# A change to a kernel

A Trainium2 kernel in raw Bass. Each change is traced through the code before it is run; then its result is given, and at the end why.

## The inputs

From the reference program:

~~~python
kernel_name = 'mk_sandwich_d2_jaxref_r8_517e64'
~~~

The reference program's inputs, by name, type and shape:

~~~text
L0_attn_x: float32 [4, 1024, 128]
L0_attn_Wq: float32 [128, 128]
L0_attn_bq: float32 [128]
L0_attn_Wk: float32 [128, 128]
L0_attn_bk: float32 [128]
L0_attn_Wv: float32 [128, 128]
L0_attn_bv: float32 [128]
L0_attn_Wo: float32 [128, 128]
L0_attn_bo: float32 [128]
L0_ffn_Wg: float32 [16, 128]
L0_ffn_W1: float32 [16, 128, 128]
L0_ffn_W2: float32 [16, 64, 128]
L0_ffn_Ws1: float32 [128, 256]
L0_ffn_Ws2: float32 [128, 128]
L1_attn_norm_w: float32 [128]
L1_attn_skip_w: float32 [256, 128]
L1_attn_in_w: float32 [256, 128]
L1_attn_conv_w: float32 [256, 1, 4]
L1_attn_conv_b: float32 [256]
L1_attn_Wd1: float32 [64, 256]
L1_attn_Wd2_w: float32 [256, 64]
L1_attn_Wd2_b: float32 [256]
L1_attn_WB: float32 [16, 256]
L1_attn_WC: float32 [16, 256]
L1_attn_A_log: float32 [256, 16]
L1_attn_W_D: float32 [256]
L1_attn_out_w: float32 [128, 256]
L1_ffn_gate_w: float32 [8, 128]
L1_ffn_w1: float32 [8, 341, 128]
L1_ffn_w2: float32 [8, 341, 128]
L1_ffn_w3: float32 [8, 128, 341]
~~~

## The kernel

This version passes the check below. Parts that the changes do not touch are left out, as marked.

~~~python
from contextlib import ExitStack
import concourse.bass as bass
from concourse import mybir
ALU = mybir.AluOpType
ACT = mybir.ActivationFunctionType
F32 = mybir.dt.float32
BF16 = mybir.dt.bfloat16
F32R = mybir.dt.float32r
AX_X = mybir.AxisListType.X
P = 128
TILES = 32
BATCHES = 4
TB = 8
GT = 4
GROUPS = 8
GW = GT * P
EPS = 1e-5
HEADS, HD = 16, 8
E0, H0 = 16, 64
PAIRS = E0 // 2
BLK0 = PAIRS + 1
E1, H1 = 8, 341
NCH = 3
BLK1 = E1 * NCH
BLKS, EXPERTS, ROWS = (BLK0, BLK1), (E0, E1), (PAIRS, E1)
ROUTING = 20
PIECE = 3
N = 16
DD = 64
TAPS = 4
ARENA = 27800
def wait(eng, sem, value):
    if isinstance(value, int) and value <= 0:
        return
    eng.wait_ge(sem, value)
def wait_alone(eng, carrier, *pairs):
    for sem, value in pairs:
        wait(eng, sem, value)
    carrier()
def pipeline(eng, slots, peel, emit, longest=2):
    for b in range(peel):
        emit(b, lambda s, lag, b=b: b * slots + s >= lag)
    with eng.Fori(peel, BATCHES) as b:
        emit(b, lambda s, lag: True)
    emit(BATCHES, lambda s, lag: s < lag)
    if longest > slots:
        emit(BATCHES + 1, lambda s, lag: s + slots < lag)
def program(nc, A, out, stages=4):
    with ExitStack() as ctx:
        def sb(name, shape, dt=F32):
            return ctx.enter_context(nc.sbuf_tensor(name, shape, dt))
        def sem(name):
            return ctx.enter_context(nc.semaphore(name))
        X = sb("X", [P, TILES, P])
        MV = sb("MV", [P, TILES, 2])
        RS = sb("RS", [P, TILES])
        ident = sb("ident", [P, P])
# ... lines 58 to 75 left out
        wbc = sb("wbc", [P, 2, P])
        pick = sb("pick", [P, 2 * N])
        pickb = sb("pickb", [P, 2 * N], BF16)
        alog = sb("alog", [P, 2, N])
        aneg = sb("aneg", [P, 2, N])
        wdd = sb("wdd", [P, 2])
        wout = sb("wout", [P, 2, P])
        wg1 = sb("wg1", [P, E1])
        pickm = sb("pickm", [P, E0])
        pickmb = sb("pickmb", [P, E0], BF16)
        identb = sb("identb", [P, P], BF16)
        ys = sb("ys", [P, 2, GT, P])
        tmp = sb("tmp", [P, GT, P])
# ... lines 89 to 98 left out
        zs = sb("zs", [P, GT, P])
        def in_place(*tensors):
            with ExitStack() as scope:
                return [scope.enter_context(nc.sbuf_tensor(*t)) for t in tensors]
# ... lines 103 to 123 left out
        BUF = (moe_buffers(0), moe_buffers(1))
        used = [0]
        def carve(*shape):
            n = 1
            for d in shape:
                n *= d
            ap = arena[:, used[0]:used[0] + n]
            used[0] += n
            assert used[0] <= ARENA, used[0]
            names = "abcde"[:len(shape)]
            if len(shape) == 1:
                return ap
            return ap.rearrange("p (" + " ".join(names) + ") -> p " + " ".join(names),
                                **{names[k]: shape[k] for k in range(1, len(shape))})
# ... lines 138 to 154 left out
        mxs = carve(2, 2, GW)
        msk = carve(2, 2, GW)
        md1 = carve(GW)
        mxb = carve(2, GW)
        mab = carve(2, GW)
        mw = carve(2, GW)
        mq = mw
        mdl = carve(2, 2, GW)
# ... lines 163 to 165 left out
        mBs = carve(2, GW)
        mdB = carve(2, 2, GW)
        mdec = carve(4, 2, GW)
        mh = carve(2, 2, GW)
        mhc = carve(N, 2)
        mP = carve(2, 2, GW)
        my = carve(2, GW)
        myg = my
        mr = carve(2, TILES)
        PS = ctx.enter_context(nc.psum_tensor("PS", [P, 8, 512], F32))
        def bank(k, n=512, p=P):
            return PS[0:p, k, 0:n]
        def bank_tiles(k, w=P):
            return PS[:, k, 0:GT * w].rearrange("p (t w) -> p t w", w=w)
        s_x = [sem(f"s_x{b}") for b in range(BATCHES)]
# ... lines 181 to 184 left out
        ep = sem("ep")
        pool_const = sem("pool_const")
        ATT = {n: sem(f"a_{n}") for n in (
# ... lines 188 to 190 left out
        F = [{n: sem(f"f{m}_{n}") for n in (
# ... lines 192 to 197 left out
        MAM = {n: sem(f"m_{n}") for n in (
            "scale_step", "ln_ready", "ln_transposed", "lnT_copied", "in_proj_ready", "in_proj_copied",
            "carry_ready", "conv_step", "skip_ready", "skip_silu_ready", "x_silu_ready", "d1_ready", "d1_copied",
            "bc_ready", "bc_copied", "bc_rest_ready", "bc_part_ready", "d2_ready", "d2_copied", "abs_ready", "exp_ready", "one_plus_exp_ready",
            "log_ready", "correction_ready", "delta_partly_ready", "delta_ready", "delta_x_ready", "b_spread",
            "b_copied", "c_spread", "delta_x_b_ready", "decay_ready", "half_scanned", "state_c_ready",
            "state_added", "y_ready", "gated_ready", "out_proj_ready", "residual_ready", "a_ready", "state_kept")}
        EPN = 4
        def group(T, g):
            return T[:, bass.ds(GT * g, GT)]
        def xt(i):
            return X[:, bass.ds(i, 1), :].rearrange("p a d -> p (a d)")
        def mean(i):
            return MV[:, bass.ds(i, 1), 0:1].rearrange("p a c -> p (a c)")
        def wide(ap, n):
            return ap.rearrange("p (t o) -> p t o", o=1).to_broadcast([P, GT, n])
        carriers = [0, 0]
        def pool_carrier():
            k = carriers[0] = (carriers[0] + 1) % 8
            nc.gpsimd.tensor_tensor(carried[:, k:k + 1], one[:, 0:1], one[:, 0:1], ALU.mult)
        def dve_carrier():
            k = carriers[1] = (carriers[1] + 1) % 8
            nc.vector.memset(carried[:, 8 + k:9 + k], 0.0)
        def pool_x_rstd(pool, st, g):
            n = GROUPS * st + g + 1
            wait(pool, x_stats, n)
            pool.tensor_tensor(vx[:, :], mvx[:, :, 1], eps[:, :], ALU.add).then_inc(vx_ok, 1)
            pool.tensor_copy(group(MV, g), mvx[:, :, :])
            wait_alone(pool, pool_carrier, (vx_ok, n))
            pool.tensor_tensor(group(RS, g), vx[:, :], mhalf[:, :], ALU.pow).then_inc(x_rstd, 1)
        def pool_y_rstd(pool, st, g):
            n = GROUPS * st + g + 1
            wait(pool, y_stats, n)
            pool.tensor_tensor(vy[:, :], mvy[:, :, 1], eps[:, :], ALU.add).then_inc(vy_ok, 1)
            wait(pool, vy_ok, n)
            pool.tensor_tensor(rsy[:, :], vy[:, :], mhalf[:, :], ALU.pow).then_inc(y_rstd, 1)
        def ep_count(st, g, c):
            per = EPN if st < stages - 1 else EPN - 1
            return EPN * GROUPS * st + per * g + c
        def stage_begins(eng, st):
            if st:
                eng.wait_ge(ep, ep_count(st - 1, GROUPS, 0))
        def dve_y_stats(dve, st, g, par):
            wait(dve, ys_ok, GROUPS * st + g + 1)
            wait(dve, y_stats, GROUPS * st + g)
            for t in range(GT):
                i = dve.bn_stats(bny[:, t, :], ys[:, par, t, :])
            i.then_inc(ep, 1)
            wait_alone(dve, dve_carrier, (ep, ep_count(st, g, 1)))
            for t in range(GT):
                i = dve.bn_aggr(mvy[:, t, :], bny[:, t, :])
            i.then_inc(y_stats, 1)
        def dve_x_update(dve, st, g, par):
            wait(dve, y_rstd, GROUPS * st + g + 1)
            for t in range(GT):
                i = dve.tensor_scalar(tmp[:, t, :], ys[:, par, t, :], mvy[:, t, 0:1], rsy[:, t:t + 1],
                                      ALU.subtract, ALU.mult)
            i.then_inc(ep, 1)
            wait(dve, ep, ep_count(st, g, 2))
            dve.tensor_tensor(group(X, g), group(X, g), tmp[:, :, :], ALU.add).then_inc(ep, 1)
        def dve_new_stats(dve, st, g):
            if st < stages - 1:
                dve_x_stats(dve, g, ep, ep_count(st, g, 4), GROUPS * (st + 1) + g, (ep, ep_count(st, g, 3)))
        def dve_x_stats(dve, g, s, n, rstd_before, *before):
            wait_alone(dve, dve_carrier, (x_stats, rstd_before), *before)
            for t in range(GT):
                i = dve.bn_stats(bnx[:, t, :], xt(GT * g + t))
            i.then_inc(s, 1)
            wait_alone(dve, dve_carrier, (s, n), (x_rstd, rstd_before))
            for t in range(GT):
                i = dve.bn_aggr(mvx[:, t, :], bnx[:, t, :])
            i.then_inc(x_stats, 1)
        def dve_ln(dve, dst, i):
            return dve.tensor_scalar(dst, xt(i), mean(i), RS[:, bass.ds(i, 1)], ALU.subtract, ALU.mult)
# ... lines 272 to 278 left out
        def const_wait(eng, st):
            eng.wait_ge(s_c[st], 16 * len(consts[st]))
        def full(t):
            return t[tuple(slice(None) for _ in t.shape)]
# ... lines 283 to 301 left out
        def _(pool):
# ... lines 303 to 329 left out
            def moe(st, m):
                f, B, buf = F[m], BLKS[m], BUF[m]
                def emit(b, ok):
                    for s in range(2):
                        g = 2 * b + s
                        for k in range(B):
                            if ok(s, 1):
                                kk, par = B * (g - 1) + k, (B * (s - 1) + k) % 2
                                wait(pool, f["product_ready"], kk + 1)
                                wait(pool, f["low_ready"], kk - 1)
                                j = k if m == 0 else k // NCH
                                if j < ROWS[m]:
                                    wait(pool, f["row_copied"], ROWS[m] * (g - 1) + j + 1)
                                    w = buf["cwB"][:, j % 2, :]
                                else:
                                    w = one[:, 0:1].to_broadcast([P, GW])
                                pool.tensor_tensor(buf["weighted"][:, par, :], buf["product"][:, par, :], w,
                                                   ALU.mult).then_inc(f["weighted_ready"], 1)
                            if ok(s, 0) and k == 3:
                                wait(pool, f["lnT_copied"], g + 1)
                                wait(pool, f["up_gate_ready"], B * (g - 1))
                                pool.tensor_tensor(buf["z"][:, s % 2, 1, :], buf["zf"][:, :],
                                                   buf["z"][:, s % 2, 0, :].bitcast(F32), ALU.subtract).then_inc(f["low_ln_ready"], 1)
                            if ok(s, 2) and k == 6:
                                pool_y_rstd(pool, st, g - 2)
                            if ok(s, 3) and k == 1 and st < stages - 1:
                                pool_x_rstd(pool, st + 1, g - 3)
                stage_begins(pool, st)
                pipeline(pool, 2, 2, emit, longest=3)
            def mamba_scales():
                pool.wait_ge(x_rstd, GROUPS * 3)
                step = MAM["scale_step"]
                pool.tensor_tensor(mr[:, 0, :], RS[:, :], RS[:, :], ALU.mult).then_inc(step, 1)
                pool.wait_ge(step, 1)
                pool.tensor_tensor(mr[:, 1, :], mr[:, 0, :], MV[:, :, 1], ALU.mult).then_inc(step, 1)
                pool.wait_ge(step, 2)
                pool.tensor_tensor(mr[:, 0, :], mr[:, 1, :], eps[:, 0:1].to_broadcast([P, TILES]), ALU.add).then_inc(step, 1)
                pool.wait_ge(step, 3)
                pool.tensor_tensor(mr[:, 1, :], mr[:, 0, :], mhalf[:, 0:1].to_broadcast([P, TILES]), ALU.pow).then_inc(step, 1)
                pool.wait_ge(step, 4)
                pool.tensor_tensor(mr[:, 0, :], mr[:, 1, :], RS[:, :], ALU.mult).then_inc(step, 1)
            def mamba_prep(s, g, n):
                if n == 1:
                    wait_alone(pool, pool_carrier, (MAM["conv_step"], 6 * g))
                    if s == 0:
                        pool.memset(mxin[:, :, 0:TAPS - 1], 0.0).then_inc(MAM["carry_ready"], 1)
                    else:
                        pool.tensor_copy(mxin[:, :, 0:TAPS - 1], mxin[:, :, GW:GW + TAPS - 1]).then_inc(MAM["carry_ready"], 1)
                if n == 13:
                    wait(pool, MAM["delta_ready"], g + 1)
                    pool.tensor_tensor(mdx[:, s % 2], mdl[:, s % 2], mxs[:, s % 2], ALU.mult).then_inc(MAM["delta_x_ready"], 1)
            def pool_dB(g, par, n):
                kk = N * g + n
                if n == 0:
                    wait(pool, MAM["delta_x_ready"], g + 1)
                wait(pool, MAM["b_copied"], kk + 1)
                wait(pool, MAM["half_scanned"], 2 * (kk - 1))
                pool.tensor_tensor(mdB[:, n % 2], mdx[:, par],
                                   mBs[:, n % 2, :].rearrange("p (o t) -> p o t", o=1).to_broadcast([P, 2, GW]),
                                   ALU.mult).then_inc(MAM["delta_x_b_ready"], 1)
            def keep_state(b, n):
                wait(pool, MAM["half_scanned"], 2 * (N * 2 * b + n + 1))
                pool.tensor_tensor(mhc[:, n, :], mh[:, n % 2, :, GW - 1], one[:, :], ALU.mult).then_inc(MAM["state_kept"], 1)
            def mamba_post(s, g, n):
                if n == 7:
                    pool_y_rstd(pool, 2, g)
                if n == 11 and stages > 3:
                    pool_x_rstd(pool, 3, g)
# ... lines 398 to 419 left out
                pool.tensor_scalar(aneg[:, :, :], aneg[:, :, :], -1.0, None, ALU.mult).then_inc(MAM["a_ready"], 1)
# ... lines 421 to 424 left out
        def _(act):
# ... lines 426 to 454 left out
            def moe(st, m):
                f, B, R, buf = F[m], BLKS[m], ROWS[m], BUF[m]
                def copy_weights(g, par):
                    wait(act, f["weights_transposed"], g + 1)
                    wait(act, f["row_ready"], R * (g - 1))
                    act.activation(buf["cwT"][0:96, par, :], bank(1, GW, 96), ACT.Copy).then_inc(f["weights_copied"], 1)
                def copy_row(g, k, j):
                    wait(act, f["row_ready"], R * g + j + 1)
                    wait(act, f["weighted_ready"], B * g + k - 1 if m == 0 else B * g + k - NCH)
                    act.activation(buf["cwB"][:, j % 2, :], bank(6), ACT.Copy).then_inc(f["row_copied"], 1)
                def prep(s, g, k):
# ... lines 466 to 472 left out
                    if k == (3, 5)[m]:
                        E = EXPERTS[m]
# ... lines 475 to 478 left out
                def post(s, g, k):
                    if k == 3:
                        wait(act, f["block_added"], B * (g + 1))
                        wait(act, f["y_transposed"], g)
                        act.activation(buf["yT"][:, :], bank(7), ACT.Copy).then_inc(f["yT_copied"], 1)
                    if k == 5:
                        wait(act, f["y_transposed"], g + 1)
                        wait(act, ep, ep_count(st, g - 2, 2))
                        act.activation(ys[:, s % 2], bank_tiles(0), ACT.Copy).then_inc(ys_ok, 1)
                def high(kk, par, at):
                    wait(act, f["weighted_ready"], kk + 1)
                    wait(act, f["block_added"], kk - 2)
                    act.activation(buf["a"][:, at, 0, :], buf["weighted"][:, par, :], ACT.Copy).then_inc(f["high_ready"], 1)
# ... lines 492 to 521 left out
            def mamba_decay(g, par, n):
                for h in range(2):
                    wait(act, MAM["delta_ready"], g + 1)
                    wait(act, MAM["half_scanned"], 2 * (N * g + n) - 7 + h)
                    act.activation(mdec[:, n % 4, h, :], mdl[:, par, h, :], ACT.Exp,
                                   scale=aneg[:, h, n:n + 1]).then_inc(MAM["decay_ready"], 1)
            def mamba_B(g, n):
                kk = N * g + n
                wait(act, MAM["b_spread"], kk + 1)
                wait(act, MAM["delta_x_b_ready"], kk - 1)
                act.activation(mBs[:, n % 2, :], bank(3 + 2 * (n % 2)), ACT.Copy).then_inc(MAM["b_copied"], 1)
            def mamba_prep(s, g, n):
                if n == 2:
                    wait(act, MAM["ln_transposed"], g + 1)
                    wait(act, MAM["skip_ready"], 2 * g)
                    act.activation(mxn, bank(6), ACT.Copy, scale=nw[:, 0:1]).then_inc(MAM["lnT_copied"], 1)
                if n in (4, 5):
                    h = n - 4
                    wait(act, MAM["in_proj_ready"], 2 * g + h + 1)
                    wait(act, MAM["carry_ready"], g + 1)
                    act.activation(mxin[:, h, TAPS - 1:TAPS - 1 + GW], bank(6 + h), ACT.Copy)
                    act.activation(mu[:, h, :], bank(6 + h), ACT.Identity, bias=cb[:, h:h + 1],
                                   scale=taps[:, h, TAPS - 1:TAPS]).then_inc(MAM["in_proj_copied"], 1)
                if n == 6:
                    wait(act, MAM["gated_ready"], g - 1)
                    for h in range(2):
                        wait(act, MAM["skip_ready"], 2 * g + h + 1)
                        act.activation(msk[:, s % 2, h, :], bank(6 + h), ACT.Silu).then_inc(MAM["skip_silu_ready"], 1)
                    wait(act, MAM["conv_step"], 6 * g + 6)
                    wait(act, MAM["y_ready"], g - 1)
                    act.activation(mxs[:, s % 2], mu[:, :, :], ACT.Silu).then_inc(MAM["x_silu_ready"], 1)
                if n == 8:
                    wait(act, MAM["d1_ready"], g + 1)
                    wait(act, MAM["d2_ready"], 2 * g)
                    act.activation(md1[0:DD, :], bank(7, GW, DD), ACT.Copy).then_inc(MAM["d1_copied"], 1)
                    wait(act, MAM["bc_ready"], g + 1)
                    wait(act, MAM["bc_part_ready"], 2 * g)
                    wait(act, MAM["state_c_ready"], N * (g - 1))
                    act.activation(mbc[:, :], bank(6), ACT.Copy)
                    act.activation(mparts[:, s % 2, :], bank(6), ACT.Copy).then_inc(MAM["bc_copied"], 1)
                if n == 10:
                    wait(act, MAM["delta_ready"], g)
                    for h in range(2):
                        wait(act, MAM["d2_ready"], 2 * g + h + 1)
                        act.activation(mxb[:, h, :], bank(6 + h), ACT.Identity, bias=bd2[:, h:h + 1]).then_inc(MAM["d2_copied"], 1)
                if n in (10, 12):
                    c, low = (0, 64) if n == 10 else (1, 96)
                    wait(act, MAM["bc_rest_ready"], 2 * g + c + 1)
                    act.activation(mparts[low:P, s % 2, :], mbc[low:P, :], ACT.Copy).then_inc(MAM["bc_part_ready"], 1)
                if n == 10:
                    wait(act, MAM["d2_copied"], 2 * g + 2)
                    act.activation(mab[:, :, :], mxb[:, :, :], ACT.Abs).then_inc(MAM["abs_ready"], 1)
                if n == 11:
                    wait(act, MAM["abs_ready"], g + 1)
                    act.activation(mab[:, :, :], mab[:, :, :], ACT.Exp, scale=-1.0).then_inc(MAM["exp_ready"], 1)
                    wait(act, MAM["exp_ready"], g + 1)
                    act.activation(mw[:, :, :], mab[:, :, :], ACT.Copy, bias=1.0).then_inc(MAM["one_plus_exp_ready"], 1)
                    act.activation(PS[:, 6:8, :], mab[:, :, :], ACT.Ln, bias=one[:, 0:1]).then_inc(MAM["log_ready"], 1)
            def mamba(b, ok):
                for s in range(2):
                    g = 2 * b + s
                    for n in range(N):
                        if ok(s, 1):
                            if n == 0:
                                mamba_decay(g - 1, (s - 1) % 2, 0)
                            if n < N - 1:
                                mamba_B(g - 1, n + 1)
                            for k in (1, 2) if n == 0 else (n + 2,) if n + 2 < N else ():
                                mamba_decay(g - 1, (s - 1) % 2, k)
                        if ok(s, 0):
                            mamba_prep(s, g, n)
                            if n == N - 1:
                                mamba_B(g, 0)
            if stages > 1:
                moe(1, 0)
            if stages > 2:
                const_wait(act, 2)
                act.activation(pickb[:, :], pick[:, :], ACT.Copy)
                act.activation(aneg[:, :, :], alog[:, :, :], ACT.Exp).then_inc(MAM["a_ready"], 1)
                stage_begins(act, 2)
                act.wait_ge(MAM["a_ready"], 2)
                pipeline(act, 2, 2, mamba)
            if stages > 3:
                moe(3, 1)
        @block.vector
        def _(dve):
            def dve_first_stats(g):
                dve.wait_ge(s_x[g // 2], 16)
                dve_x_stats(dve, g, ATT["x_read"], g + 1, g)
            dve_first_stats(0)
            dve_first_stats(1)
            def attention(b, ok):
                for s in range(TB):
                    q = s % 2
                    if ok(s, 0):
                        i = TB * b + s
                        if s % GT == 0:
                            wait(dve, x_rstd, (TB // GT) * b + s // GT + 1)
                        wait(dve, ATT["ln_transposed"], i - 1)
                        dve_ln(dve, az[:, q, :], i).then_inc(ATT["ln_ready"], 1)
                    if ok(s, 1):
                        i = TB * b + s - 1
# ... lines 624 to 626 left out
                        dve.scalar_tensor_tensor(aphi[:, 1 - q, :], bank(1, 2 * P), 0.0, aex[:, 1 - q, :],
                                                 ALU.max, ALU.add).then_inc(ATT["feature_ready"], 1)
                    if ok(s, 2):
                        i = TB * b + s - 2
# ... lines 631 to 665 left out
                def v(ap):
                    return ap[:, :, 0:E]
                def cwp(i):
                    return buf["cwp"][:, :, 32 * i:32 * i + E]
# ... lines 670 to 675 left out
                def step(i):
                    i.then_inc(f["routing_step"], 1)
                    c[0] += 1
                    wait(dve, f["routing_step"], R * g + c[0])
                def largest(sel, j):
                    step(dve.tensor_reduce(r_m, sel, AX_X, ALU.max))
                    step(dve.tensor_tensor(eq, sel, wide(r_m, E), ALU.is_ge))
                    step(dve.tensor_tensor(eq, eq, rank, ALU.mult))
                    step(dve.tensor_reduce(r_m, eq, AX_X, ALU.max))
                    step(dve.tensor_tensor(oh[j], rank, wide(r_m, E), ALU.is_equal))
# ... lines 686 to 717 left out
            def moe(st, m):
                f, B, buf = F[m], BLKS[m], BUF[m]
                part_at = ({2: 0, 4: 1, 5: 2, 7: 3}, {3: 0, 7: 1, 9: 2, 11: 3})[m]
                def low(kk, par, at):
                    wait(dve, f["high_ready"], kk + 1)
                    wait(dve, f["block_added"], kk - 2)
                    dve.tensor_tensor(buf["a"][:, at, 1, :], buf["weighted"][:, par, :],
                                      buf["a"][:, at, 0, :].bitcast(F32), ALU.subtract).then_inc(f["low_ready"], 1)
                def emit(b, ok):
                    for s in range(2):
                        g = 2 * b + s
                        for k in range(B):
                            kk, par = B * (g - 1) + k, (B * (s - 1) + k) % 2
                            if ok(s, 1):
                                wait(dve, f["silu_ready"], kk + 1)
                                wait(dve, f["weighted_ready"], kk - 1)
                                dve.tensor_tensor(buf["product"][:, par, :], bank(2 + par), buf["silu"][:, par, :],
                                                  ALU.mult).then_inc(f["product_ready"], 1)
                            if ok(s, 1) and k > 0 or ok(s, 2) and k == 0:
                                low(kk - 1, 1 - par, (k - 1) % 3)
                            if ok(s, 0) and k == 0:
                                wait(dve, x_rstd, GROUPS * st + g + 1)
                                wait(dve, f["ln_transposed"], g)
                                for t in range(GT):
                                    i = dve_ln(dve, zs[:, t, :], GT * g + t)
                                i.then_inc(f["ln_ready"], 1)
                            if ok(s, 0) and k in part_at:
                                routing(m, s, g, part_at[k])
                            if ok(s, 2) and k == 6:
                                dve_y_stats(dve, st, g - 2, s % 2)
                            if ok(s, 3) and k == 0:
                                dve_x_update(dve, st, g - 3, (s - 1) % 2)
                            if ok(s, 3) and k == 1:
                                dve_new_stats(dve, st, g - 3)
                stage_begins(dve, st)
                const_wait(dve, st)
                dve.memset(buf["cwp"][:, :, :], 0.0)
                if m == 0:
                    dve.tensor_copy(pickmb[:, :], pickm[:, :])
                    dve.tensor_copy(identb[:, :], ident[:, :])
                    dve.tensor_copy(buf["wide"][:, :, :],
                                    pickm[:, :].rearrange("p (e u) -> p e u", u=1).to_broadcast([P, E0, H0]))
                dve.memset(carried[:, 15:16], 0.0).then_inc(f["constants_ready"], 1)
                dve.wait_ge(f["constants_ready"], 1)
                for c in range(B // PIECE):
                    piece = slice(PIECE * c, PIECE * c + PIECE)
                    dve.wait_ge(f["high_weights_ready"], c + 1)
                    dve.tensor_tensor(buf["w"][:, 1, piece], wm[m][:, piece], buf["w"][:, 0, piece].bitcast(F32),
                                      ALU.subtract).then_inc(f["low_weights_ready"], 1)
                pipeline(dve, 2, 2, emit, longest=3)
            def mamba_prep(s, g, n):
                if n == 0:
                    wait(dve, MAM["ln_transposed"], g)
                    for t in range(GT):
                        i = dve.tensor_scalar(zs[:, t, :], xt(GT * g + t), mean(GT * g + t), mr[:, 0, bass.ds(GT * g + t, 1)],
                                              ALU.subtract, ALU.mult)
                    i.then_inc(MAM["ln_ready"], 1)
                if n in (4, 5):
                    h = n - 4
                    wait(dve, MAM["in_proj_copied"], 2 * g + h + 1)
                    for k in range(TAPS - 1):
                        dve.scalar_tensor_tensor(mu[:, h, :], mxin[:, h, k:k + GW], taps[:, h, k:k + 1], mu[:, h, :],
                                                 ALU.mult, ALU.add).then_inc(MAM["conv_step"], 1)
                        if k < TAPS - 2:
                            wait(dve, MAM["conv_step"], 6 * g + 3 * h + k + 1)
                if n in (9, 11):
                    c, low = (0, 64) if n == 9 else (1, 96)
                    wait(dve, MAM["bc_copied"], g + 1)
                    if n == 11:
                        wait(dve, MAM["bc_part_ready"], 2 * g + 1)
                    dve.tensor_tensor(mbc[low:P, :], mbc[low:P, :], mparts[low:P, s % 2, :], ALU.subtract)\
                       .then_inc(MAM["bc_rest_ready"], 1)
                if n == 11:
                    wait(dve, MAM["one_plus_exp_ready"], g + 1)
                    dve.scalar_tensor_tensor(mq[:, :, :], mw[:, :, :], -1.0, mab[:, :, :], ALU.add, ALU.subtract)\
                       .then_inc(MAM["correction_ready"], 1)
                if n == 12:
                    wait(dve, MAM["log_ready"], g + 1)
                    dve.scalar_tensor_tensor(mxb[:, :, :], mxb[:, :, :], 0.0, PS[:, 6:8, :], ALU.max, ALU.add)\
                       .then_inc(MAM["delta_partly_ready"], 1)
                    wait(dve, MAM["delta_partly_ready"], g + 1)
                    wait(dve, MAM["correction_ready"], g + 1)
                    wait(dve, MAM["decay_ready"], 2 * N * (g - 1))
                    dve.tensor_tensor(mdl[:, s % 2], mxb[:, :, :], mq[:, :, :], ALU.subtract).then_inc(MAM["delta_ready"], 1)
            def mamba_post(s, g, n):
                if n == 0:
                    wait(dve, MAM["state_added"], N * g + N)
                    wait(dve, MAM["out_proj_ready"], g)
                    for h in range(2):
                        i = dve.scalar_tensor_tensor(my[:, h, :], mxs[:, s % 2, h, :], wdd[:, h:h + 1], bank(h),
                                                     ALU.mult, ALU.add)
                    i.then_inc(MAM["y_ready"], 1)
                    wait(dve, MAM["y_ready"], g + 1)
                    dve.tensor_tensor(myg[:, :, :], my[:, :, :], msk[:, s % 2], ALU.mult).then_inc(MAM["gated_ready"], 1)
                if n == 2:
                    wait(dve, ep, ep_count(2, g - 1, 2))
                    for t in range(GT):
                        i = dve_ln(dve, ys[:, s % 2, t, :], GT * g + t)
                    i.then_inc(MAM["residual_ready"], 1)
                if n == 3:
                    wait(dve, MAM["residual_ready"], g + 1)
                    wait(dve, MAM["out_proj_ready"], g + 1)
                    dve.tensor_tensor(ys[:, s % 2], bank_tiles(7), ys[:, s % 2], ALU.add).then_inc(ys_ok, 1)
                if n == 6:
                    dve_y_stats(dve, 2, g, s % 2)
                if n == 8:
                    dve_x_update(dve, 2, g, s % 2)
                if n == 10:
                    dve_new_stats(dve, 2, g)
            def mamba(b, ok):
                for s in range(2):
                    g = 2 * b + s
                    for n in range(N):
                        if ok(s, 1):
# ... lines 832 to 834 left out
                            if s == 1:
                                wait(dve, MAM["state_kept"], N * b + n - 1)
                            elif n == 0:
                                wait(dve, MAM["state_kept"], N * b)
                            for h in range(2):
                                wait(dve, MAM["decay_ready"], 2 * kk + h + 1)
                                first = 0.0 if s == 1 else mhc[:, n, h:h + 1]
                                dve.tensor_tensor_scan(mh[:, n % 2, h, :], mdec[:, n % 4, h, :], mdB[:, n % 2, h, :], first,
                                                       ALU.mult, ALU.add).then_inc(MAM["half_scanned"], 1)
                            wait(dve, MAM["half_scanned"], 2 * kk + 2)
                            wait(dve, MAM["c_spread"], kk + 1)
                            wait(dve, MAM["state_added"], kk - 1)
                            dve.tensor_tensor(mP[:, n % 2], mh[:, n % 2],
                                              bank(2 + 2 * (n % 2)).rearrange("p (o t) -> p o t", o=1).to_broadcast([P, 2, GW]),
                                              ALU.mult).then_inc(MAM["state_c_ready"], 1)
                        if ok(s, 2):
                            mamba_post(s, g - 2, n)
                        if ok(s, 0):
                            mamba_prep(s, g, n)
            if stages > 1:
                moe(1, 0)
            if stages > 2:
                stage_begins(dve, 2)
                dve.wait_ge(MAM["scale_step"], 5)
                const_wait(dve, 2)
                pipeline(dve, 2, 2, mamba)
            if stages > 3:
                moe(3, 1)
        @block.tensor
        def _(pe):
            mm = pe.matmul
            def attention(b, ok):
                for s in range(TB):
                    q = s % 2
                    if ok(s, 2):
# ... lines 870 to 881 left out
                        mm(bank(5, P), aphi[:, q, P:2 * P], av[:, q, :], start=(s == 2), stop=True,
                           skip_group_check=True).then_inc(ATT["state_added"], 1)
                    if ok(s, 0):
                        i = TB * b + s
                        wait(pe, ATT["ln_ready"], i + 1)
                        wait(pe, ATT["lnT_copied"], i)
                        wait(pe, ATT["oT_copied"], i - 3)
# ... lines 889 to 921 left out
            def transpose_zs(f, g, k):
                wait(pe, f["ln_ready"], g + 1)
                wait(pe, f["lnT_copied"], g)
                for t in range(GT):
                    r = pe.transpose(PS[:, k, t * P:t * P + P], zs[:, t, :], ident[:, :])
                r.then_inc(f["ln_transposed"], 1)
            def split_product(out, w, x, start, stop):
                mm(out, w[:, 0], x[:, 0], start=start, stop=False)
                mm(out, w[:, 1], x[:, 0], start=False, stop=False)
                return mm(out, w[:, 0], x[:, 1], start=False, stop=stop)
            def moe(st, m):
                f, B, R, buf = F[m], BLKS[m], ROWS[m], BUF[m]
                def transpose_weights(g):
                    wait(pe, f["weights_ready"], g + 1)
                    for t in range(GT):
                        r = mm(PS[0:96, 1, t * P:t * P + P], buf["cwp"][:, t, :], identb[:, :], start=True, stop=True)
                    r.then_inc(f["weights_transposed"], 1)
                def spread_weights(s, g, j):
                    if j == 0:
                        wait(pe, f["weights_copied"], g + 1)
                    wait(pe, f["row_copied"], R * g + j)
                    if m == 0:
                        w = buf["wide"][0:96, 2 * j:2 * j + 2, :].rearrange("p e u -> p (e u)")
                    else:
                        w = pickmb[0:96, j:j + 1].to_broadcast([96, P])
                    mm(bank(6), w, buf["cwT"][0:96, (s - 1) % 2, :], start=True, stop=True).then_inc(f["row_ready"], 1)
# ... lines 948 to 961 left out
                def post(s, g, k, prep):
                    if k == 4:
                        wait(pe, f["yT_copied"], g + 1)
                        wait(pe, f["lnT_copied"], g + 3 if prep else GROUPS)
                        for t in range(GT):
                            r = pe.transpose(PS[:, 0, t * P:t * P + P], buf["yT"][:, t * P:t * P + P], ident[:, :])
                        r.then_inc(f["y_transposed"], 1)
                def down(kk, k, g):
                    wait(pe, f["low_ready"], kk + 1)
                    if k == 0:
                        wait(pe, f["yT_copied"], g)
                    split_product(bank(7), buf["w"][:, :, k, 2, :], buf["a"][:, k % 3],
                                  start=(k == 0), stop=(k == B - 1)).then_inc(f["block_added"], 1)
# ... lines 975 to 1008 left out
            def row(k, par, j):
                return mm(bank(k), pickb[:, j:j + 1].to_broadcast([P, P]), mparts[:, par, :], start=True, stop=True)
            def mamba_B(g, par, n):
                kk = N * g + n
                if n == 0:
                    wait(pe, MAM["bc_part_ready"], 2 * g + 2)
                wait(pe, MAM["b_copied"], kk - 1)
                row(3 + 2 * (n % 2), par, n).then_inc(MAM["b_spread"], 1)
            def add_state(g, n):
                kk = N * g + n
                wait(pe, MAM["state_c_ready"], kk + 1)
                if n == 0:
                    wait(pe, MAM["y_ready"], g)
                for h in range(2):
                    r = mm(bank(h), ident[:, :], mP[:, n % 2, h, :], start=(n == 0), stop=(n == N - 1))
                r.then_inc(MAM["state_added"], 1)
            def mamba_prep(s, g, n):
                par = s % 2
                if n == 1:
                    wait(pe, MAM["delta_partly_ready"], g)
                    transpose_zs(MAM, g, 6)
                if n in (3, 4):
                    h = n - 3
                    wait(pe, MAM["lnT_copied"], g + 1)
                    if h == 1:
                        wait(pe, ys_ok, GROUPS * 2 + g - 1)
                    mm(bank(6 + h), win[:, h * P:h * P + P], mxn, start=True, stop=True).then_inc(MAM["in_proj_ready"], 1)
                if n == 5:
                    for h in range(2):
                        wait(pe, MAM["in_proj_copied"], 2 * g + h + 1)
                        mm(bank(6 + h), wskip[:, h * P:h * P + P], mxn, start=True, stop=True).then_inc(MAM["skip_ready"], 1)
                if n == 7:
                    wait(pe, MAM["x_silu_ready"], g + 1)
                    wait(pe, MAM["skip_silu_ready"], 2 * g + 2)
                    for h in range(2):
                        r = mm(bank(7, GW, DD), wd1[:, h, :], mxs[:, par, h, :], start=(h == 0), stop=(h == 1))
                    r.then_inc(MAM["d1_ready"], 1)
                    for h in range(2):
                        r = mm(bank(6), wbc[:, h, :], mxs[:, par, h, :], start=(h == 0), stop=(h == 1))
                    r.then_inc(MAM["bc_ready"], 1)
                if n == 9:
                    wait(pe, MAM["d1_copied"], g + 1)
                    wait(pe, MAM["bc_copied"], g + 1)
                    for h in range(2):
                        mm(bank(6 + h), wd2[:, h * P:h * P + P], md1[0:DD, :], start=True, stop=True).then_inc(MAM["d2_ready"], 1)
            def mamba_post(s, g, n, prep):
                if n == 2:
                    wait(pe, MAM["gated_ready"], g + 1)
                    wait(pe, MAM["delta_partly_ready"], g + 2 if prep else GROUPS)
                    for t in range(GT):
                        for h in range(2):
                            r = mm(PS[:, 7, t * P:t * P + P], myg[:, h, t * P:t * P + P], wout[:, h, :],
                                   start=(h == 0), stop=(h == 1))
                    r.then_inc(MAM["out_proj_ready"], 1)
            def mamba(b, ok):
                for s in range(2):
                    g = 2 * b + s
                    for n in range(N):
                        if ok(s, 1):
                            kk = N * (g - 1) + n
                            for k in (1, 2) if n == 0 else (n + 2,) if n + 2 < N else ():
                                mamba_B(g - 1, (s - 1) % 2, k)
                            wait(pe, MAM["state_c_ready"], kk - 1)
                            row(2 + 2 * (n % 2), (s - 1) % 2, N + n).then_inc(MAM["c_spread"], 1)
                            if n > 0:
                                add_state(g - 1, n - 1)
                        if ok(s, 0):
                            mamba_prep(s, g, n)
                        if ok(s, 2):
                            mamba_post(s, g - 2, n, ok(s, 0))
                        if ok(s, 0) and n == N - 1:
                            mamba_B(g, s % 2, 0)
                    if ok(s, 1):
                        add_state(g - 1, N - 1)
            if stages > 1:
                moe(1, 0)
            if stages > 2:
                stage_begins(pe, 2)
                pe.wait_ge(MAM["a_ready"], 1)
                pipeline(pe, 2, 2, mamba)
            if stages > 3:
                moe(3, 1)
STAGES = 4
def kernel(**inputs):
    import numpy as np
    import concourse.bacc as bacc
# ... lines 1095 to 1098 left out
    def halves(w):
        return c(w.reshape(2, P, -1).transpose(1, 0, 2))
    def blocks(w1, shared):
        pairs = w1.reshape(PAIRS, 2, P, H0).transpose(2, 0, 1, 3).reshape(P, PAIRS, P)
        return np.concatenate([pairs, shared[:, None, :]], axis=1)
# ... lines 1104 to 1141 left out
    aps = {n: nc.dram_tensor("in_" + n, v.shape, mb.dt.from_np(v.dtype), kind="ExternalInput").ap()
           for n, v in arrays.items()}
    out = nc.dram_tensor("out_x", a["L0_attn_x"].shape, mb.dt.float32, kind="ExternalOutput").ap()
# ... lines 1145 to 1148 left out
~~~

## The check

Each version is built for the chip and then run in the instruction-level simulator with its race detector on. The run must end, and the outputs must be finite and agree with the reference within bounds. A version can fail by a data race, a semaphore race, a deadlock, NaN or inf, wrong values, a read of memory that it has not written, or a refusal by the build. The simulator fills memory that was never written with NaN and refuses most reads of bytes that still belong to an earlier tile. The race detector takes semaphore waits and drains, with what follows from them, as order. Queue order serves between TensorE's matmuls and transposes, except in the row-tile case below; on another engine it does not order a compute instruction's write after an earlier compute instruction's read, whatever the distance. It also counts as data races, when nothing orders them, two engines on one PSUM bank and 32-partition quadrant, reads included; two matmuls from different row tiles of one tiling mode into one bank and quadrant; and two Pool instructions in which different Q7 cores both read or both write the same 16 partitions, the cores being counted from each operand's start partition. A wait on an engine's compute instruction covers its earlier compute instructions. Most reads of SBUF or PSUM bytes last written under another tensor's name are refused, padding included.

## Change 1, to the kernel above

~~~diff
--- before.py
+++ after.py
@@ -28,7 +28,7 @@
 N = 16
 DD = 64
 TAPS = 4
-ARENA = 27800
+ARENA = 27850
 def wait(eng, sem, value):
     if isinstance(value, int) and value <= 0:
         return
@@ -79,6 +79,7 @@
         alog = sb("alog", [P, 2, N])
         aneg = sb("aneg", [P, 2, N])
         wdd = sb("wdd", [P, 2])
+        diag = sb("diag", [P, 2, P])
         wout = sb("wout", [P, 2, P])
         wg1 = sb("wg1", [P, E1])
         pickm = sb("pickm", [P, E0])
@@ -169,9 +170,8 @@
         mh = carve(2, 2, GW)
         mhc = carve(N, 2)
         mP = carve(2, 2, GW)
-        my = carve(2, GW)
-        myg = my
-        mr = carve(2, TILES)
+        myg = carve(2, GW)
+        mr = carve(4, TILES)
         PS = ctx.enter_context(nc.psum_tensor("PS", [P, 8, 512], F32))
         def bank(k, n=512, p=P):
             return PS[0:p, k, 0:n]
@@ -201,7 +201,7 @@
             "bc_ready", "bc_copied", "bc_rest_ready", "bc_part_ready", "d2_ready", "d2_copied", "abs_ready", "exp_ready", "one_plus_exp_ready",
             "log_ready", "correction_ready", "delta_partly_ready", "delta_ready", "delta_x_ready", "b_spread",
             "b_copied", "c_spread", "delta_x_b_ready", "decay_ready", "half_scanned", "state_c_ready",
-            "state_added", "y_ready", "gated_ready", "out_proj_ready", "residual_ready", "a_ready", "state_kept")}
+            "state_added", "gated_ready", "diagonal_ready", "out_proj_ready", "residual_ready", "a_ready", "state_kept")}
         EPN = 4
         def group(T, g):
             return T[:, bass.ds(GT * g, GT)]
@@ -368,6 +368,14 @@
                 pool.tensor_tensor(mr[:, 1, :], mr[:, 0, :], mhalf[:, 0:1].to_broadcast([P, TILES]), ALU.pow).then_inc(step, 1)
                 pool.wait_ge(step, 4)
                 pool.tensor_tensor(mr[:, 0, :], mr[:, 1, :], RS[:, :], ALU.mult).then_inc(step, 1)
+                pool.wait_ge(step, 5)
+                pool.tensor_tensor(mr[:, 1, :], mr[:, 0, :], MV[:, :, 0], ALU.mult).then_inc(step, 1)
+                pool.wait_ge(step, 6)
+                pool.tensor_scalar(mr[:, 2, :], mr[:, 1, :], -1.0, None, ALU.mult).then_inc(step, 1)
+                pool.wait_ge(step, 7)
+                pool.tensor_tensor(mr[:, 1, :], RS[:, :], MV[:, :, 0], ALU.mult).then_inc(step, 1)
+                pool.wait_ge(step, 8)
+                pool.tensor_scalar(mr[:, 3, :], mr[:, 1, :], -1.0, None, ALU.mult).then_inc(step, 1)
             def mamba_prep(s, g, n):
                 if n == 1:
                     wait_alone(pool, pool_carrier, (MAM["conv_step"], 6 * g))
@@ -375,7 +383,12 @@
                         pool.memset(mxin[:, :, 0:TAPS - 1], 0.0).then_inc(MAM["carry_ready"], 1)
                     else:
                         pool.tensor_copy(mxin[:, :, 0:TAPS - 1], mxin[:, :, GW:GW + TAPS - 1]).then_inc(MAM["carry_ready"], 1)
-                if n == 13:
+                if n == 12:
+                    wait(pool, MAM["delta_partly_ready"], g + 1)
+                    wait(pool, MAM["correction_ready"], g + 1)
+                    wait(pool, MAM["decay_ready"], 2 * N * (g - 1))
+                    pool.tensor_tensor(mdl[:, s % 2], mxb[:, :, :], mq[:, :, :], ALU.subtract).then_inc(MAM["delta_ready"], 1)
+                if n == 14:
                     wait(pool, MAM["delta_ready"], g + 1)
                     pool.tensor_tensor(mdx[:, s % 2], mdl[:, s % 2], mxs[:, s % 2], ALU.mult).then_inc(MAM["delta_x_ready"], 1)
             def pool_dB(g, par, n):
@@ -525,12 +538,26 @@
                     wait(act, MAM["half_scanned"], 2 * (N * g + n) - 7 + h)
                     act.activation(mdec[:, n % 4, h, :], mdl[:, par, h, :], ACT.Exp,
                                    scale=aneg[:, h, n:n + 1]).then_inc(MAM["decay_ready"], 1)
+            def act_norm(dst, i, bias, scale):
+                scales = mr[:, scale, bass.ds(i, 1)] if scale is not None else RS[:, bass.ds(i, 1)]
+                return act.activation(dst, xt(i), ACT.Identity, bias=mr[:, bias, bass.ds(i, 1)], scale=scales)
+            def mamba_post(s, g, n):
+                if n == 1:
+                    wait(act, ep, ep_count(2, g - 1, 2))
+                    for t in range(GT):
+                        i = act_norm(ys[:, s % 2, t, :], GT * g + t, 3, None)
+                    i.then_inc(MAM["residual_ready"], 1)
             def mamba_B(g, n):
                 kk = N * g + n
                 wait(act, MAM["b_spread"], kk + 1)
                 wait(act, MAM["delta_x_b_ready"], kk - 1)
                 act.activation(mBs[:, n % 2, :], bank(3 + 2 * (n % 2)), ACT.Copy).then_inc(MAM["b_copied"], 1)
             def mamba_prep(s, g, n):
+                if n == 0:
+                    wait(act, MAM["ln_transposed"], g)
+                    for t in range(GT):
+                        i = act_norm(zs[:, t, :], GT * g + t, 2, 0)
+                    i.then_inc(MAM["ln_ready"], 1)
                 if n == 2:
                     wait(act, MAM["ln_transposed"], g + 1)
                     wait(act, MAM["skip_ready"], 2 * g)
@@ -548,7 +575,7 @@
                         wait(act, MAM["skip_ready"], 2 * g + h + 1)
                         act.activation(msk[:, s % 2, h, :], bank(6 + h), ACT.Silu).then_inc(MAM["skip_silu_ready"], 1)
                     wait(act, MAM["conv_step"], 6 * g + 6)
-                    wait(act, MAM["y_ready"], g - 1)
+                    wait(act, MAM["gated_ready"], g - 1)
                     act.activation(mxs[:, s % 2], mu[:, :, :], ACT.Silu).then_inc(MAM["x_silu_ready"], 1)
                 if n == 8:
                     wait(act, MAM["d1_ready"], g + 1)
@@ -588,6 +615,8 @@
                                 mamba_B(g - 1, n + 1)
                             for k in (1, 2) if n == 0 else (n + 2,) if n + 2 < N else ():
                                 mamba_decay(g - 1, (s - 1) % 2, k)
+                        if ok(s, 2):
+                            mamba_post(s, g - 2, n)
                         if ok(s, 0):
                             mamba_prep(s, g, n)
                             if n == N - 1:
@@ -600,6 +629,7 @@
                 act.activation(aneg[:, :, :], alog[:, :, :], ACT.Exp).then_inc(MAM["a_ready"], 1)
                 stage_begins(act, 2)
                 act.wait_ge(MAM["a_ready"], 2)
+                act.wait_ge(MAM["scale_step"], 9)
                 pipeline(act, 2, 2, mamba)
             if stages > 3:
                 moe(3, 1)
@@ -766,12 +796,6 @@
                                       ALU.subtract).then_inc(f["low_weights_ready"], 1)
                 pipeline(dve, 2, 2, emit, longest=3)
             def mamba_prep(s, g, n):
-                if n == 0:
-                    wait(dve, MAM["ln_transposed"], g)
-                    for t in range(GT):
-                        i = dve.tensor_scalar(zs[:, t, :], xt(GT * g + t), mean(GT * g + t), mr[:, 0, bass.ds(GT * g + t, 1)],
-                                              ALU.subtract, ALU.mult)
-                    i.then_inc(MAM["ln_ready"], 1)
                 if n in (4, 5):
                     h = n - 4
                     wait(dve, MAM["in_proj_copied"], 2 * g + h + 1)
@@ -795,25 +819,11 @@
                     wait(dve, MAM["log_ready"], g + 1)
                     dve.scalar_tensor_tensor(mxb[:, :, :], mxb[:, :, :], 0.0, PS[:, 6:8, :], ALU.max, ALU.add)\
                        .then_inc(MAM["delta_partly_ready"], 1)
-                    wait(dve, MAM["delta_partly_ready"], g + 1)
-                    wait(dve, MAM["correction_ready"], g + 1)
-                    wait(dve, MAM["decay_ready"], 2 * N * (g - 1))
-                    dve.tensor_tensor(mdl[:, s % 2], mxb[:, :, :], mq[:, :, :], ALU.subtract).then_inc(MAM["delta_ready"], 1)
             def mamba_post(s, g, n):
                 if n == 0:
                     wait(dve, MAM["state_added"], N * g + N)
                     wait(dve, MAM["out_proj_ready"], g)
-                    for h in range(2):
-                        i = dve.scalar_tensor_tensor(my[:, h, :], mxs[:, s % 2, h, :], wdd[:, h:h + 1], bank(h),
-                                                     ALU.mult, ALU.add)
-                    i.then_inc(MAM["y_ready"], 1)
-                    wait(dve, MAM["y_ready"], g + 1)
-                    dve.tensor_tensor(myg[:, :, :], my[:, :, :], msk[:, s % 2], ALU.mult).then_inc(MAM["gated_ready"], 1)
-                if n == 2:
-                    wait(dve, ep, ep_count(2, g - 1, 2))
-                    for t in range(GT):
-                        i = dve_ln(dve, ys[:, s % 2, t, :], GT * g + t)
-                    i.then_inc(MAM["residual_ready"], 1)
+                    dve.tensor_tensor(myg[:, :, :], PS[:, 0:2, :], msk[:, s % 2], ALU.mult).then_inc(MAM["gated_ready"], 1)
                 if n == 3:
                     wait(dve, MAM["residual_ready"], g + 1)
                     wait(dve, MAM["out_proj_ready"], g + 1)
@@ -855,7 +865,9 @@
                 moe(1, 0)
             if stages > 2:
                 stage_begins(dve, 2)
-                dve.wait_ge(MAM["scale_step"], 5)
+                for h in range(2):
+                    i = dve.tensor_scalar(diag[:, h, :], ident[:, :], wdd[:, h:h + 1], None, ALU.mult)
+                i.then_inc(MAM["diagonal_ready"], 1)
                 const_wait(dve, 2)
                 pipeline(dve, 2, 2, mamba)
             if stages > 3:
@@ -1014,13 +1026,15 @@
                     wait(pe, MAM["bc_part_ready"], 2 * g + 2)
                 wait(pe, MAM["b_copied"], kk - 1)
                 row(3 + 2 * (n % 2), par, n).then_inc(MAM["b_spread"], 1)
-            def add_state(g, n):
+            def add_state(g, par, n):
                 kk = N * g + n
                 wait(pe, MAM["state_c_ready"], kk + 1)
                 if n == 0:
-                    wait(pe, MAM["y_ready"], g)
+                    wait(pe, MAM["gated_ready"], g)
+                    for h in range(2):
+                        mm(bank(h), diag[:, h, :], mxs[:, par, h, :], start=True, stop=False)
                 for h in range(2):
-                    r = mm(bank(h), ident[:, :], mP[:, n % 2, h, :], start=(n == 0), stop=(n == N - 1))
+                    r = mm(bank(h), ident[:, :], mP[:, n % 2, h, :], start=False, stop=(n == N - 1))
                 r.then_inc(MAM["state_added"], 1)
             def mamba_prep(s, g, n):
                 par = s % 2
@@ -1071,7 +1085,7 @@
                             wait(pe, MAM["state_c_ready"], kk - 1)
                             row(2 + 2 * (n % 2), (s - 1) % 2, N + n).then_inc(MAM["c_spread"], 1)
                             if n > 0:
-                                add_state(g - 1, n - 1)
+                                add_state(g - 1, (s - 1) % 2, n - 1)
                         if ok(s, 0):
                             mamba_prep(s, g, n)
                         if ok(s, 2):
@@ -1079,12 +1093,13 @@
                         if ok(s, 0) and n == N - 1:
                             mamba_B(g, s % 2, 0)
                     if ok(s, 1):
-                        add_state(g - 1, N - 1)
+                        add_state(g - 1, (s - 1) % 2, N - 1)
             if stages > 1:
                 moe(1, 0)
             if stages > 2:
                 stage_begins(pe, 2)
                 pe.wait_ge(MAM["a_ready"], 1)
+                pe.wait_ge(MAM["diagonal_ready"], 1)
                 pipeline(pe, 2, 2, mamba)
             if stages > 3:
                 moe(3, 1)
~~~

### Trace

1. Hunks in the diff's order.
- `ARENA` goes from 27800 to 27850 fp32 words per partition.
- New SBUF tensor `diag` [P, 2, P] fp32.
- `my` goes; `myg` gets its own carve of the same size. `mr` goes from 2 to 4 rows of 32.
- Semaphore `y_ready` goes, `diagonal_ready` comes.
- Pool `mamba_scales`: four more steps, using `mr` rows 1, 2 and 3.
- Pool `mamba_prep`: n == 12 now computes `mdl`; `mdx` moves from 13 to 14.
- Act: `act_norm`, a residual write of `ys` at post n == 1, a `zs` write at prep n == 0, `gated_ready` in place of `y_ready`, and a wait `scale_step` 9.
- DVE: loses `zs`, `mdl`, `my` and the residual; `myg` is read straight from PSUM banks 0 and 1. `diag` is built before `const_wait(dve, 2)`, and the `scale_step` wait goes.
- PE: `add_state` starts each group with `diag` against `mxs`, waits `gated_ready`, and waits `diagonal_ready` once.

2. Space. `diag` adds 2*128*4 = 1024 bytes per partition and the arena 50*4 = 200. `mr` grows by 64 words, so the carve assert needs the old use to be at most 27786. Some carves are left out, so neither total can be formed.

3. `mr` chain. Step 5 leaves rstd' in row 0. Row 1 becomes mean*rstd' (6), row 2 its negative (7), row 1 mean*RS (8), row 3 its negative (9). Does step 8 overwrite row 1 while step 7 reads it? `pool.wait_ge(step, 7)` stands between. Increments total 9, and Act waits for 9. The algebra (x - mean)*s = x*s - mean*s holds for both scale choices.

4. Act writing `zs`. For g = 0, `ln_transposed` needs no count, and stage 1's transposes of `zs` precede `stage_begins(act, 2)` through the outputs they feed. For g = 3 the wait is `ln_transposed` >= 3, so group 2's transposes are done. `ACT.Identity` with [P,1] scale and bias in SBUF is a legal form.

5. Act writing `ys`. At g = 0, `ep_count(2, -1, 2)` is 64 - 4 + 2 = 62, below the 64 that `stage_begins` already demands. At g = 3 it is 64 + 8 + 2 = 74, the end of the group 2 update's reads of `ys`, which follow all reads of group 1's half. DVE's add waits `residual_ready` g + 1. Does `X` change under the Act reads? `dve_x_update` for g comes after `y_rstd`, hence after `ys_ok` and `residual_ready`. `RS` for stage 3 is rewritten only after that update.

6. Pool computing `mdl`. It waits `delta_partly_ready` and `correction_ready` g + 1, so `mxb` and `mq` are complete. Act's next `mxb` write waits `delta_ready` g, and its later `mw` write follows that. Is Pool's own old read of `mdl[:, s % 2]` for `mdx` ordered? Decay count 2N(g-1) covers group g-2, whose last decay waits scans that consumed `mdB`, and each `mdB` follows `delta_x_ready` for that group. The printed scan lines omit the `mdB` wait itself (lines 832 to 834 left out), so this link is only partly visible.

7. Deadlock. At slot 12 Pool waits for DVE's slot 12 `delta_partly_ready`, and DVE's slot 12 first scans n = 12, which needs `mdB` 12. Whether Pool issues that before its prep lies in the omitted Pool loop (lines 398 to 419). No printed line makes a cycle. Act's post at n == 1 needs only the preceding group's update, made at slot 8 of DVE's previous trip, so that part closes.

8. PSUM banks 0 and 1. For g = 0, n = 0, PE issues `diag` with start=True into bank 0 and bank 1, one group per bank, then 16 accumulating matmuls in each. The Trainium skill's PSUM page says the first matmul clears the bits of its bank and quadrants; the two h groups use different banks. For g = 1 the start waits `gated_ready` >= 1, so DVE has read both banks. `PS[:, 0:2, :]` is one PSUM input beside an SBUF `msk`, which is legal. The value D*x + sum matches the old formula.

9. `mxs` lifetime. PE has waited `x_silu_ready` for the same group at n == 7. Act overwrites the half for g after `gated_ready` g - 1, meaning group g-2's gating finished, which waited `state_added` and so covers the new `diag` matmuls. `myg` is rewritten only after `out_proj_ready` g. `msk` has the same guard as before.

10. `diag` build. The DVE order now is:
`stage_begins(dve, 2)`
`i = dve.tensor_scalar(diag[:, h, :], ident[:, :], wdd[:, h:h + 1], None, ALU.mult)`
`const_wait(dve, 2)`
Who writes `wdd`, and what tells DVE that it has landed? It is the mamba skip weight, used only in stage 2, and `const_wait` waits `s_c[st]` for 16 * len(consts[st]). The list itself (lines 272 to 278) is left out, but stage 2 is where a mamba weight belongs.

11. Could an earlier wait cover it? `stage_begins(dve, 2)` waits `ep` >= 64, and `ep` is raised by DVE's own stage 1 instructions. In stage 1 DVE did `const_wait(dve, 1)`, a different semaphore. Act's `const_wait(act, 2)` comes after its `moe(1, 0)` and signals only `a_ready`, which DVE does not wait for. The removed `scale_step` wait likewise came before the old const wait. In the old code the first read of `wdd` was in post, after `const_wait(dve, 2)`. Now the read precedes it.

12. Does DMA timing rescue it? The Trainium skill's DMA page says only the full completion increment shows that data has landed. An early landing may give correct numbers, yet the read and the DMA write have no order between them. `diagonal_ready` makes PE wait for DVE but adds nothing before the DVE read. `ident` was already in use in earlier stages, so it is not the doubtful operand.

13. Weighing. The space assert and the Pool slot 12 order stay open on unseen lines. The read of `wdd` ahead of its load wait is unordered on every schedule by the printed lines. The expected first failure is a data race between the constant's DMA write and DVE's `tensor_scalar`; residual doubt is an omitted wait that covers stage 2's constants earlier.

Verdict before the run: it fails with a data race (chance of passing: 12 in 100).

### Result

The version failed with a data race.

~~~text
RaceCondition: Single-core race (core 0)
READ(wdd) without proper synchronization with prior op WRITE(wdd) that updates s_c2 to 112, but this READ only waited on s_c2 >= 0. The prior op is SDMA packets on HWDGE queue of SP (qSPDynamicHW) engines 0,1,2,3,4,5,6,7,8,9,10,11,12,13,14,15 (#21 on engine 0).
Prior Instruction I-73 :  SP DMACopy out=[dt.float32@wdd_set:[[2, 128], [1, 2]]] in=[dt.float32@in_wdd_set:[[2, 128], [1, 2]]] queue=qSPDynamicHW mode=Copy oob_is_err=True cce_op=AluOpType.bypass single_packet=False ant_dge_precooked=True  update:S[s_c2]+=16
Current Instruction I-8349 : DVE TensorScalarPtr wait:S[ep]>=64 out=[dt.float32@diag_set:[[256, 128], [1, 128]]] in=[dt.float32@ident_set:[[128, 128], [1, 128]], dt.float32@wdd_set:[[2, 128], [1, 1]]] op0=AluOpType.mult reverse0=False op1=AluOpType.bypass reverse1=False apply_transpose=False is_tensor_scalar_addr=False is_scalar_tensor_tensor=False is_tensor_tensor_scan=False negate_second_output=False 
~~~

## Trying a fix

Steps 10 to 12 found it: I-8349, the `diag` `tensor_scalar`, reads `wdd` having waited `s_c2` >= 0, while DMA I-73 takes `s_c2` to 112. Its `ep` >= 64 is only `stage_begins(dve, 2)`. `const_wait(dve, 2)` must precede the build; no other printed constant read slipped.

~~~diff
--- before.py
+++ after.py
@@ -866,8 +866,8 @@
             if stages > 2:
                 stage_begins(dve, 2)
+                const_wait(dve, 2)
                 for h in range(2):
                     i = dve.tensor_scalar(diag[:, h, :], ident[:, :], wdd[:, h:h + 1], None, ALU.mult)
                 i.then_inc(MAM["diagonal_ready"], 1)
-                const_wait(dve, 2)
                 pipeline(dve, 2, 2, mamba)
             if stages > 3:
~~~

The wait for the full count of stage 2's constants now stands before both reads of `wdd`, and `diagonal_ready` carries that order to PE. No count or space total changes, and DVE made this wait anyway before its pipeline. The remaining risk is a hidden fault: if the left-out Pool loop runs `mamba_prep` ahead of `pool_dB`, Pool's slot 12 wait on `delta_partly_ready` would deadlock against DVE's scan 12. The other printed guards hold, so passing is likely. Chance of passing: 83 in 100.

The patched version passed the check.

The pass confirms that the missing load wait was the fault and that the hidden deadlock feared at Pool's slot 12 does not appear; the patched version was not run on a chip. The patch cures the fault and keeps the whole change. It gives up only building `diag` before all of stage 2's constants have landed.

## Why change 1 failed

The deciding rule comes from the Trainium skill's DMA page: only the full completion increment shows that a load has landed. Before the change, DVE read `wdd` only in `mamba_post`, inside the pipeline and so after the wait.

The hazard is real on a chip. A late load would put stale bytes in `diag`; the load is likely issued far earlier, so a run may often escape. That is not run.

The trace in hindsight. The trace's forecast was right. Steps 10 and 11 decided it and hold: they set the `wdd` read against the position of `const_wait(dve, 2)` and found no earlier wait that covers the load.

Step 10 inferred from a left-out list that `wdd` belongs to stage 2's loads; `s_c2` in the message confirms it.

Steps 2, 6 and 7 left open the arena total, the `mdl` reuse chain and the Pool order at slot 12, all resting on omitted lines. The patched version keeps these parts unchanged and passes, which settles them for this check: the carves fit, no race is reported on `mdl`, and no deadlock appears.

To carry over. When a change moves the first read of a DMA-loaded constant into a stage's setup code, check that the reading engine's wait on that load's semaphore, or an order derived from it, stands before the new read and not merely before the main loop.
